# A change to a kernel

A Trainium2 kernel in raw Bass. Each change is traced through the code before it is run; then its result is given, and at the end why.

## The inputs

From the reference program:

~~~python
kernel_name = 'mk_pixart_resid_d2_seqx_r8_7bfd85'
~~~

The reference program's inputs, by name, type and shape:

~~~text
x: float32 [2, 512, 128]
cond_1024: float32 [2, 128]
ctx_1024: float32 [2, 154, 128]
mask_BxS_bf0: bool [2, 512]
mask_BxS2_bf0: bool [2, 154]
L0_xcond_n1_w: float32 [6, 256, 128]
L0_xcond_n1_b: float32 [6, 256]
L0_xcond_n2_w: float32 [6, 256, 128]
L0_xcond_n2_b: float32 [6, 256]
L0_xcond_n3_w: float32 [6, 256, 128]
L0_xcond_n3_b: float32 [6, 256]
L0_xcond_qkv_w: float32 [6, 384, 128]
L0_xcond_so_w: float32 [6, 128, 128]
L0_xcond_cq_w: float32 [6, 128, 128]
L0_xcond_ck_w: float32 [6, 128, 128]
L0_xcond_cv_w: float32 [6, 128, 128]
L0_xcond_co_w: float32 [6, 128, 128]
L0_xcond_f1_w: float32 [6, 512, 128]
L0_xcond_f1_b: float32 [6, 512]
L0_xcond_f2_w: float32 [6, 128, 512]
L0_xcond_f2_b: float32 [6, 128]
L0_ffn_ln_gamma: float32 [128]
L0_ffn_ln_beta: float32 [128]
L0_ffn_gate_w: float32 [8, 128]
L0_ffn_w1: float32 [8, 256, 128]
L0_ffn_w2: float32 [8, 128, 256]
L1_xcond_W_att: float32 [256, 128]
L1_xcond_V_att: float32 [128, 1]
L1_xcond_Wi: float32 [256, 384]
L1_xcond_Uh: float32 [128, 384]
L1_xcond_b: float32 [384]
L1_ffn_gate_w: float32 [128, 8]
L1_ffn_sh_gate: float32 [128, 256]
L1_ffn_sh_up: float32 [128, 256]
L1_ffn_sh_down: float32 [256, 128]
L1_ffn_rt_gate: float32 [8, 128, 256]
L1_ffn_rt_up: float32 [8, 128, 256]
L1_ffn_rt_down: float32 [8, 256, 128]
~~~

## The kernel

This version passes the check below. Parts that the changes do not touch are left out, as marked.

~~~python
from contextlib import ExitStack
import numpy as np
import concourse.bass as bass
from concourse import mybir
FP32 = mybir.dt.float32
BF16 = mybir.dt.bfloat16
ALU = mybir.AluOpType
ACT = mybir.ActivationFunctionType
AX = mybir.AxisListType
P = 128
B, S, S2, D = 2, 512, 154, 128
NL, H, HD = 6, 16, 8
DFF = 512
NE, FE = 8, 256
EPS = 1e-5
NT = B * S // P
TB = S // P
TAIL = 32
SC = P + TAIL
NEG = -1.0e30
ONES = float(np.array([0x3F803F80], np.uint32).view(np.float32)[0])
SCALE = 1.0 / float(np.sqrt(np.float32(HD)))
# ... lines 23 to 37 stand in the diff
ITEMS = [(0, "k", 0), (1, "q", 0), (1, "k", 0), (2, "q", 1), (2, "k", 1), (3, "q", 0), (4, "q", 1)]
ITEM_L = len(ITEMS)
RD_L, RD_AT = 7, [1, 3, 5, 6, 7]
# ... lines 41 to 47 stand in the diff
    ctx = ExitStack()
    with ctx:
        def sb(name, shape, dt=FP32):
            return ctx.enter_context(nc.sbuf_tensor(name, shape, dt))
        def sem(name):
            return ctx.enter_context(nc.semaphore(name))
        bank = [ctx.enter_context(nc.psum_tensor(f"bank{i}", [P, 512], FP32)) for i in range(8)]
        scratch = nc.dram_tensor("stack_scratch", (2, NSLOT, P, 2, S), BF16, kind="Internal").ap()
        ident = sb("ident", [P, P])
# ... lines 57 to 61 left out
        XN = sb("XN", [P, NT, D])
        XT = sb("XT", [P, B * S])
        condT = sb("condT", [P, B])
        ctxT = sb("ctxT", [P, B, SC])
# ... lines 66 to 69 left out
        stacks = sb("stacks", [P, 2, H * B * S // 2])
# ... lines 71 to 73 left out
        AD = sb("AD", [P, NL, 3, 2, B])
        ADL = sb("ADL", [P, 3, 2, B])
        WA = sb("WA", [P, 12 * D])
# ... lines 77 to 96 stand in the diff
        mask_raw = mask_words.bitcast(mybir.dt.uint8)
        orec = sb("orec", [P, 2, UH, TB])
        att = sb("att", [P, NT, D])
        attT = XT
        HL = share[:, 0:4 * B * S].rearrange("p (n t) -> p n t", t=S)
        H0 = stacks[:, :, :].rearrange("p a n -> p (a n)").rearrange("p (n t) -> p n t", t=S)
        HT = stacks[:, :, :].rearrange("p a n -> p (a n)")[:, 0:(2 * NE + 2) * S].rearrange("p (n t) -> p n t", t=S)
        RT = att[:, :, :].rearrange("p t d -> p (t d)")
        sg = PTT
        gb = sb("gb", [P, 2])
        mg = sb("mg", [P, 2, NE])
# ... lines 108 to 120 stand in the diff
        th = work[:, KB:2 * KB].rearrange("p (b s) -> p b s", b=B)
        ex = work[:, 2 * KB:3 * KB].rearrange("p (b s) -> p b s", b=B)
        EW = work[:, 3 * KB:6 * KB].rearrange("p (b g s) -> p b g s", b=B, g=3)
        prod = work[:, 6 * KB:9 * KB].rearrange("p (g b s) -> p g b s", b=B, g=3)
# ... lines 125 to 145 left out
        small_in = sem("small_in")
        scan_in = sem("scan_in")
        expert_in = sem("expert_in")
        expert2_in = sem("expert2_in")
        wa_in, wf_in = sem("wa_in"), sem("wf_in")
        const_ready, stack_ones = sem("const_ready"), sem("stack_ones")
        mask_ready, mask_dma = sem("mask_ready"), sem("mask_dma")
        ad_ps, ad_ready, adl_ready = sem("ad_ps"), sem("ad_ready"), sem("adl_ready")
        dve_step = sem("dve_step")
        pool_step = sem("pool_step")
        ln_st, ln_rs, ln_xn = sem("ln_st"), sem("ln_rs"), sem("ln_xn")
        tp_ps, xt_ready = sem("tp_ps"), sem("xt_ready")
        qk_ps, rot_done, hi_done, r1_done, mid_done, lo_done = [
            sem(n) for n in ("qk_ps", "rot_done", "hi_done", "r1_done", "mid_done", "lo_done")]
# ... lines 160 to 166 stand in the diff
        out_done, x_done = sem("out_done"), sem("x_done")
        rt_ready, rt_step, rt_exp, lg_ps = [sem(n) for n in ("rt_ready", "rt_step", "rt_exp", "lg_ps")]
        up_ps, up_ready, hid_ready, down_ps, weighed = [sem(n) for n in ("up_ps", "up_ready", "hid_ready", "down_ps", "weighed")]
        ep_ps, ep_ready, gx_ps, gx_ready, gx_zero, gs_ready, ho_ready, ho_ps = [
            sem(n) for n in ("ep_ps", "ep_ready", "gx_ps", "gx_ready", "gx_zero", "gs_ready", "ho_ready", "ho_ps")]
        u_ps, u_ready, h_new, gate_ps, hb_ready = [sem(n) for n in ("u_ps", "u_ready", "h_new", "gate_ps", "hb_ready")]
        th_ready, score_ps, max_ready, ex_ready = [[sem(f"{n}{b}") for b in range(B)]
                                                   for n in ("th_ready", "score_ps", "max_ready", "ex_ready")]
        dot_ready = [sem(f"dot_ready{g}") for g in range(3)]
        erec_ready, r_scaled, r_pre, r_ready, z_scaled, z_pre, z_ready = [
            sem(n) for n in ("erec_ready", "r_scaled", "r_pre", "r_ready", "z_scaled", "z_pre", "z_ready")]
        hh_ready, q_ready, ca_ready, c_pre, c_ready, zt_ready, omz_ready, zh_ready, hz_ready = [
            sem(n) for n in ("hh_ready", "q_ready", "ca_ready", "c_pre", "c_ready", "zt_ready", "omz_ready", "zh_ready", "hz_ready")]
        apart_dve, apart_pe, apart_sp = sem("apart_dve"), sem("apart_pe"), sem("apart_sp")
        block = ctx.enter_context(nc.Block())
        NSMALL = 10
        def wcol(k):
            return WA[:, k * D:(k + 1) * D]
# ... lines 185 to 190 stand in the diff
            nc.gpsimd.memset(GX[:, :, 3, :], 0.0)
            nc.gpsimd.memset(GX[:, S:S + U, 0:3, :], 0.0).then_inc(gx_zero, 1)
            inverse_root(LN0 + 3)
# ... lines 194 to 202 left out
                    g.wait_ge(hb_ready, blk * U + (k + 1) * half_u)
                    nc.gpsimd.tensor_copy(GS[:, k * half_u:(k + 1) * half_u, :, :],
                                          GX[:, bass.ds(blk * U + (U + k * half_u), half_u), :, :]).then_inc(gs_ready, 1)
            inverse_root(LN0 + 4)
        def post_scalar(act, turned):
            turned(TP0)
            for b in range(B):
                act.wait_ge(tp_ps, TP0 + B + b + 1)
                nc.scalar.activation(RT[:, b * S:(b + 1) * S], bank[b][:, :], ACT.Identity, scale=gb[:, 0:1],
                                     bias=gb[:, 1:2]).then_inc(rt_ready, 1)
            act.wait_ge(rt_step, 1)
            nc.scalar.activation(lg[:, 2, :, :], lg[:, 1, :, :], ACT.Exp).then_inc(rt_exp, 1)
# ... lines 215 to 219 left out
            nc.scalar.copy(EP, bank[0][:, 0:B * S2].rearrange("p (b s) -> p b s", b=B)).then_inc(ep_ready, 1)
            for b in range(B):
                nc.scalar.copy(EW[:, b, :, :], bank[1 + 6 * b][:, 0:3 * S2].rearrange("p (g s) -> p g s", g=3)).then_inc(ep_ready, 1)
            for n in range(3 * B):
                b, gate = n // 3, n % 3
                act.wait_ge(gx_ps, n + 1)
                nc.scalar.activation(GX[:, 0:S, gate, b], bank[2 + n % 5][:, :], ACT.Identity,
                                     bias=sbias[:, gate:gate + 1]).then_inc(gx_ready, 1)
# ... lines 228 to 246 left out
            for b in range(B):
                act.wait_ge(tp_ps, TP0 + 4 * B + b + 1)
                nc.scalar.copy(RT[:, b * S:(b + 1) * S], bank[b][:, :]).then_inc(rt_ready, 1)
# ... lines 250 to 254 left out
        def post_vector(v, link, run_norm):
# ... lines 256 to 266 left out
            def weigh(n_experts, comb, done):
                groups = -(-n_experts // 4)
                for j in range(NT):
                    for q in range(groups):
                        v.wait_ge(down_ps, done + j * groups + q + 1)
                        for e in range(4 * q, min(4 * q + 4, n_experts)):
                            src = bank[6 + (j * groups + q) % 2][:, (e % 4) * D:(e % 4 + 1) * D]
# ... lines 274 to 282 left out
            v.wait_ge(ln_xn, XN0 + NT)
# ... lines 284 to 287 left out
            V.tensor_tensor(lg[:, 1, :, :], lg[:, 0, :, :], wide(small[:, 0, :]), ALU.subtract).then_inc(rt_step, 1)
# ... lines 289 to 291 left out
            link(V.tensor_tensor(lg[:, 3, :, :], lg[:, 2, :, :], wide(small[:, 2, :]), ALU.mult))
            first_greatest(lg[:, 3, :, :], small[:, 3, :], lg[:, 4, :, :], small[:, 4, :], lg[:, 5, :, :])
            link(V.scalar_tensor_tensor(out=lg[:, 6, :, :], in0=lg[:, 5, :, :], scalar=-2.0, in1=lg[:, 3, :, :],
                                        op0=ALU.mult, op1=ALU.add))
            first_greatest(lg[:, 6, :, :], small[:, 5, :], lg[:, 7, :, :], small[:, 6, :], lg[:, 8, :, :])
            link(V.tensor_tensor(lg[:, 5, :, :], lg[:, 5, :, :], lg[:, 8, :, :], ALU.add))
# ... lines 298 to 304 stand in the diff
            weigh(NE, lg[:, 9, :, :], 0)
            run_norm(XI, XN, LN0 + 3)
            scan_vector(v)
            for b in range(B):
                v.wait_ge(ho_ps, b + 1)
                x = XI[:, TB * b:TB * (b + 1), :]
                link(V.tensor_tensor(x, x, bank[b][:, :].rearrange("p (t d) -> p t d", t=TB), ALU.add))
# ... lines 312 to 318 left out
            for j in range(NT):
                V.tensor_scalar(Y[:, j, :], XN[:, j, :], small[:, 3, j:j + 1], None, ALU.mult).then_inc(ln_xn, 1)
            for b in range(B):
                for n in range(b * N1, (b + 1) * N1):
                    v.wait_ge(up_ready, B * N0 + n + 1)
                    if n == N1:
                        v.wait_ge(down_ps, 2 * NT + 3 * TB)
                    V.tensor_tensor(HT[:, n % N1, :], sg[:, n % 2, :], bank[3 + 2 * (n % 2)][:, :], ALU.mult).then_inc(hid_ready, 1)
                for j in range(TB * b, TB * (b + 1)):
                    for q in range(3):
                        v.wait_ge(down_ps, 2 * NT + j * 3 + q + 1)
                        for e in range(4 * q, min(4 * q + 4, NE + 1)):
                            src = bank[6 + (j * 3 + q) % 2][:, (e % 4) * D:(e % 4 + 1) * D]
# ... lines 332 to 339 left out
        def scan_vector(v):
# ... lines 341 to 343 left out
            with v.Fori(0, S // U) as blk:
                for k in range(U):
                    n = blk * U + (k + 1)
                    before = HR[:, (k - 1) % U, :]
                    def dot(gate, b, scale):
                        V.scalar_tensor_tensor(out=prod[:, gate, b, :], in0=ex[:, b, :], scalar=scale, in1=EW[:, b, gate, :],
                                               op0=ALU.mult, op1=ALU.mult, accum_out=gr[:, gate, b:b + 1]).then_inc(dot_ready[gate], 1)
# ... lines 351 to 353 left out
                    V.tensor_scalar(hhalf[:, :], before, 0.5, None, ALU.mult).then_inc(hh_ready, 1)
                    for b in range(B):
                        v.wait_ge(score_ps[b], n)
                        V.tensor_reduce(nm[:, b:b + 1], bank[b][:, 0:S2], AX.X, ALU.max, negate=True).then_inc(max_ready[b], 1)
# ... lines 358 to 363 left out
                    TT(hb[:, :, :], bank[2][:, 0:4 * B].rearrange("p (g b) -> p g b", b=B), GS[:, k, :, :], ALU.add).then_inc(hb_ready, 1)
# ... lines 365 to 370 left out
                    TT(gr[:, 1, :], gr[:, 1, :], erec[:, :], ALU.mult).then_inc(r_scaled, 1)
# ... lines 372 to 374 left out
                    TT(gr[:, 1, :], gr[:, 1, :], hb[:, 1, :], ALU.add).then_inc(r_pre, 1)
# ... lines 376 to 401 left out
        def post_tensor(pe, turn):
            mm = nc.tensor.matmul
# ... lines 404 to 457 left out
            with pe.Fori(0, S // U) as blk:
                for k in range(U):
# ... lines 460 to 462 left out
                    mm(bank[3][:, 0:B], watt[:, 0, :], h, start=True, stop=True).then_inc(u_ps, 1)
                    mm(bank[2][:, 0:B], uh[:, 0:D], h, start=True, stop=True)
                    for b in range(B):
                        pe.wait_ge(th_ready[b], n)
                        mm(bank[b][:, 0:S2], vrep[:, :], th[:, b, :], start=True, stop=True).then_inc(score_ps[b], 1)
# ... lines 468 to 482 left out
            for b in range(B):
                for n in range(b * N1, (b + 1) * N1):
# ... lines 485 to 487 left out
                    cols = slice((c % 2) * P, (c % 2 + 1) * P)
                    src = (RT if c < 2 * NE else XT)[:, b * S:(b + 1) * S]
                    mm(bank[2 + 2 * (n % 2)][:, :], EWA[:, c // 2, cols], src, start=True, stop=True)
                    mm(bank[3 + 2 * (n % 2)][:, :], EWB[:, c // 2, cols], src, start=True, stop=True).then_inc(up_ps, 1)
# ... lines 492 to 494 left out
        def _(sp):
            for dst, src in ((XI[:, :, :], x_d.rearrange("b (t p) d -> p (b t) d", p=P)),
                             (ident[:, :], ident_d), (condT[:, :], cond_d), (rot[:, :, :], rot_d),
                             (ctxT[:, :, 0:S2], ctx_d.rearrange("b d s -> d b s")),
                             (rev[:, :, :], rev_d), (NW[:, :, :], nw_d), (NB[:, :, :], nb_d),
                             (mask_words[0:1, 0:B * S // 4], mask_d),
                             (mask_words[0:1, B * S // 4:(B * S + B * S2) // 4], mask2_d)):
                sp.dma_start(dst, src).then_inc(small_in, 16)
# ... lines 503 to 515 stand in the diff
                sp.sem_inc(apart_sp, 1)
                k0 = 0 if kinds[0][0] == "q" else 1
                for s in range(NSLOT):
                    if len(kinds) == 2:
                        src = parts[:, j, :, :, :].rearrange("p k c t -> p (k c) t")
                        step = 3 + K_PART[s] - Q_PART[s]
                        src = src[:, Q_PART[s]:Q_PART[s] + step + 1:step, 0:n]
                        dst = scratch[j, s, :, :, 0:n]
                    else:
                        src = parts[:, j, k0, (Q_PART, K_PART)[k0][s], 0:n]
                        dst = scratch[j, s, :, k0, 0:n]
                    sp.dma_start(dst, src).then_inc(stack_wr, 16)
                sp.wait_ge(stack_wr, (l * PARTS_L + i + 1) * NSLOT * 16)
                sp.sem_inc(apart_sp, 1)
                for kind, dst in kinds:
                    sp.dma_start(dst, scratch[j, :, :, 0 if kind == "q" else 1, 0:n].rearrange(
                        "s (d h) t -> (s d) h t", h=H)).then_inc(stack_rd, 16)
                sp.wait_ge(stack_rd, (l * RD_L + RD_AT[i]) * 16)
                sp.sem_inc(apart_sp, 1)
            def maxima(l, u):
                b, h0 = (u % NU) // (H // UH), UH * (u % (H // UH))
                sp.wait_ge(m_ready, (l * UNIT_L + u + 1) * 2)
                sp.sem_inc(apart_sp, 1)
# ... lines 539 to 541 left out
                sp.wait_ge(m_dma, (l * UNIT_L + u + 1) * 32)
                sp.sem_inc(apart_sp, 1)
            with sp.Fori(0, NL) as l:
                sp.wait_ge(ln_st, l * LN_L + 1)
                sp.sem_inc(apart_sp, 1)
                sp.dma_start(WA[:, :], wa_d[bass.ds(l, 1), :, :].rearrange("a p n -> p (a n)")).then_inc(wa_in, 16)
                sp.wait_ge(layer_done, l + 1)
# ... lines 549 to 565 stand in the diff
                sp.dma_start(dst, src).then_inc(expert_in, 16)
            for b in range(B):
                sp.wait_ge(x_done, b + 1)
                sp.dma_start(out_d[b].rearrange("(t p) d -> p t d", p=P), XI[:, TB * b:TB * (b + 1), :]).then_inc(out_done, 16)
# ... lines 570 to 586 stand in the diff
                nc.gpsimd.tensor_tensor(rstd[:, :], vpe[:, :], half[:, :], ALU.pow).then_inc(ln_rs, 1)
            inverse_root(1)
            g.wait_ge(ad_ready, 2)
# ... lines 590 to 597 left out
        def _(act):
# ... lines 599 to 605 left out
            with act.Fori(0, NL) as l:
                def item_cols(m):
                    i, kind, b = ITEMS[m]
                    return i % 2, 0 if kind == "q" else 1, B * SC if i == 0 else S
                def high(m):
                    j, k, n = item_cols(m)
                    act.wait_ge(rot_done, l * ITEM_L + m + 1)
                    if ITEMS[m][0] >= 2:
                        act.wait_ge(stack_wr, (l * PARTS_L + ITEMS[m][0] - 1) * NSLOT * 16)
                    nc.scalar.copy(parts[:, j, k, 0, 0:n], rF[:, m % 3, 0:n]).then_inc(hi_done, 1)
                def middle(m):
                    j, k, n = item_cols(m)
                    act.wait_ge(r1_done, l * ITEM_L + m + 1)
                    nc.scalar.copy(parts[:, j, k, 1, 0:n], rA[:, m % 3, 0:n]).then_inc(mid_done, 1)
# ... lines 620 to 631 left out
                nc.scalar.copy(VC[:, :, :, 0:HD], bank[6][:, 0:B * D].rearrange("p (b h d) -> p b h d", b=B, h=H)).then_inc(v_ready, 1)
# ... lines 633 to 639 left out
                def self_values(b):
                    act.wait_ge(v_ps, l * V_L + 3 + b)
                    nc.scalar.copy(VP[:, TB * b:TB * (b + 1), :, 0:HD],
                                   bank[6 + b][:, :].rearrange("p (t h d) -> p t h d", t=TB, h=H)).then_inc(v_ready, 1)
                rotations([0, 1, 2, 3, 4], {3: lambda: self_values(0)})
                self_values(1)
# ... lines 646 to 682 stand in the diff
                norm(1)
                rotations([5, 6])
                attention(1)
# ... lines 686 to 692 left out
        def _(v):
# ... lines 694 to 699 left out
            def layer_norm(src, dst):
# ... lines 701 to 707 left out
                V.tensor_scalar(vpe[:, :], mv[:, :, 1], EPS, None, ALU.add).then_inc(ln_st, 1)
                yield
                for j in range(NT):
                    V.tensor_scalar(dst[:, j, :], src[:, j, :], mv[:, j, 0:1], rstd[:, j:j + 1],
                                    ALU.subtract, ALU.mult).then_inc(ln_xn, 1)
                yield
            def run_norm(src, dst, n):
                steps = layer_norm(src, dst)
# ... lines 716 to 722 stand in the diff
            V.tensor_scalar(mask_row[0:1, 0:B * S], mask_raw[0:1, 0:B * S], NEG, None, ALU.mult).then_inc(mask_ready, 1)
            for b in range(B):
                V.tensor_scalar(mask_row[0:1, B * S + b * SC:B * S + b * SC + S2],
                                mask_raw[0:1, B * S + b * S2:B * S + (b + 1) * S2], NEG, None, ALU.mult).then_inc(mask_ready, 1)
# ... lines 727 to 731 left out
            V.tensor_scalar(ad[:, :, 0, :], ad[:, :, 0, :], 1.0, None, ALU.add).then_inc(ad_ready, 2)
            v.wait_ge(ln_xn, NT)
            v.sem_inc(layer_done, 1)
            before = chain["n"]
            with v.Fori(0, NL) as l:
                chain["base"] = l * DVE_L + before
                chain["n"] = 0
                def item_cols(m):
                    i, kind, b = ITEMS[m]
                    return i % 2, 0 if kind == "q" else 1, B * SC if i == 0 else S
                def rotate(m):
# ... lines 743 to 756 left out
                    V.tensor_tensor(rF[:, r, 0:n], rA[:, r, 0:n], rB[:, r, 0:n], ALU.add).then_inc(rot_done, 1)
                def residue(m):
# ... lines 759 to 761 left out
                    V.tensor_tensor(rA[:, m % 3, 0:n], rF[:, m % 3, 0:n], parts[:, j, k, 0, 0:n], ALU.subtract).then_inc(r1_done, 1)
# ... lines 763 to 773 left out
                            residue(ms[k - 1])
                        if k >= 2:
                            low(ms[k - 2])
# ... lines 777 to 791 stand in the diff
                                        orec[:, u % 2, :, :].unsqueeze(3).to_broadcast([P, UH, TB, HD]),
                                        ALU.mult).then_inc(att_ready, 1)
                    def maxima(u):
                        ku = kind * NU + u
# ... lines 796 to 806 stand in the diff
                            u, hl = slot // UH, slot % UH
                            if hl == 0 and kind * NU + u >= 2:
                                v.wait_ge(m_ps, l * UNIT_L + kind * NU + u - 1)
                            if kind == 0:
                                for qt in range(TB):
                                    n = TB * slot + qt
                                    v.wait_ge(s1_ps, l * S1_L + n + 1)
                                    V.tensor_reduce(nmax[:, u % 2, hl * TB + qt:hl * TB + qt + 1], bank[2 + n % 2][:, :],
                                                    AX.X, ALU.max, negate=True).then_inc(s1_max, 1)
                            else:
                                for qp in range(2):
                                    n = B * H * TB + 2 * slot + qp
                                    v.wait_ge(s1_ps, l * S1_L + n + 1)
# ... lines 820 to 828 stand in the diff
                run_norm(Y, XN, l * LN_L + 2)
                rotations([0, 1, 2, 3, 4])
                attention(0)
                run_norm(Y, XN, l * LN_L + 3)
                rotations([5, 6])
                attention(1)
                run_norm(Y, XN, l * LN_L + 4)
# ... lines 836 to 846 left out
        def _(pe):
            mm = nc.tensor.matmul
# ... lines 849 to 854 left out
            pe.wait_ge(const_ready, 2)
            pe.wait_ge(ad_ready, 2)
            def turn(src, xn_before, dst=bank, after=None):
                for b in range(B):
                    for t in range(TB):
                        j = TB * b + t
# ... lines 861 to 867 stand in the diff
                    c = 2 + 2 * (m % 2)
                    if m >= 2:
                        pe.wait_ge(rot_done, l * ITEM_L + m - 1)
                    n = B * SC if i == 0 else S
                    mm(bank[c][:, 0:n], wcol(pair[0]), src, start=True, stop=True)
                    mm(bank[c + 1][:, 0:n], wcol(pair[1]), src, start=True, stop=True).then_inc(qk_ps, 1)
                def attention(kind):
                    k_stack = KS if kind == 0 else KC
                    def first(j, i):
                        b, h = j // H, j % H
                        if kind == 0:
# ... lines 879 to 881 left out
                            mm(bank[2 + n % 2][:, :], QS[0:ROWS1, b, h, i * P:(i + 1) * P],
                               KS[0:ROWS1, b, h, :], start=True, stop=True).then_inc(s1_ps, 1)
                        else:
# ... lines 885 to 887 left out
                            ins = mm(bank[2 + n % 2][:, 256 * (i % 2):256 * (i % 2) + S2],
                                     QS[0:ROWS1, b, h, i * P:(i + 1) * P],
                                     KC[0:ROWS1, h, b * SC:b * SC + S2], start=True, stop=True)
                            if i % 2:
# ... lines 892 to 905 stand in the diff
                            if j % UH == 0:
                                pe.wait_ge(s2_exp, l * S2_L + n - 1)
# ... lines 908 to 979 stand in the diff
                project(0, (CK, CKR), ctxT[:, :, :].rearrange("p b s -> p (b s)"))
                for b in range(B):
                    ins = mm(bank[6][:, b * D:(b + 1) * D], ctxT[:, b, 0:P], wcol(CV), start=True, stop=True)
# ... lines 983 to 1037 left out
    return rot.reshape(P, 2, S), np.eye(P, dtype=np.float32), np.ascontiguousarray(rev)
def layout(a):
# ... lines 1040 to 1055 left out
    rot, ident, rev = tables()
# ... lines 1057 to 1085 left out
~~~

## The check

Each version is built for the chip and then run in the instruction-level simulator with its race detector on. The run must end, and the outputs must be finite and agree with the reference within bounds. A version can fail by a data race, a semaphore race, a deadlock, NaN or inf, wrong values, a read of memory that it has not written, or a refusal by the build. The simulator fills memory that was never written with NaN and refuses most reads of bytes that still belong to an earlier tile.

## Change 1, to the kernel above

~~~diff
--- before.py
+++ after.py
@@ -23,15 +23,18 @@
 Q_PART = [0, 1, 2, 0, 1, 0]
 K_PART = [0, 0, 0, 1, 1, 2]
 NSLOT = len(Q_PART)
-MASK_ROW = NSLOT * HD
-MAX_ROW = MASK_ROW + 1
-ROWS1 = MASK_ROW + 1
-ROWS2 = MAX_ROW + 2
+PROD = NSLOT * HD
+MASK_ROW = 64
+MAX_ROW = 96
+ROWS1 = MAX_ROW
 WQ, WQR, WK, WKR, WV, WO, CQ, CQR, CK, CKR, CV, CO = range(12)
-LEAD = 6
+LEAD = [6, 8]
 UH = 4
 NU = B * H // UH
 NPT = 3
+PT_AT = [0, 2, 5, 9]
+PT_TILES = 14
+HC = 32
 U = 32
 LN_L, XN_L, TP_L = 3, 3 * NT, 3 * B
 PARTS_L = 5
@@ -41,7 +44,8 @@
 S1_L = B * H * TB + B * H * 2
 S2_L = B * H * TB + B * H + NU
 V_L, VR_L, UNIT_L = 4, 7, 2 * NU
-PV_L = B * H + NU
+STEPS = B * H + TB - 1
+PV_L = STEPS + NU
 DVE_L = 35
 def build(nc, x_d, cond_d, ctx_d, mask_d, mask2_d, rot_d, ident_d, rev_d, nw_d, nb_d, wa_d, wf_d, f1b_d, f2b_d,
           gb_d, mg_d, w1_d, w2_d, watt_d, vatt_d, wi_d, uh_d, sb_d, rgate_d, eg_d, eu_d, ed_d, out_d):
@@ -77,20 +81,21 @@
         WF = sb("WF", [P, 2 * DFF])
         F1B = sb("F1B", [P, 4])
         F2B = sb("F2B", [P, D])
-        QS = stacks[0:ROWS2, 0, :].bitcast(BF16).rearrange("p (b h t) -> p b h t", b=B, h=H)
-        KS = stacks[0:ROWS2, 1, :].bitcast(BF16).rearrange("p (b h t) -> p b h t", b=B, h=H)
+        QS = stacks[0:P, 0, :].bitcast(BF16).rearrange("p (b h t) -> p b h t", b=B, h=H)
+        KS = stacks[0:P, 1, :].bitcast(BF16).rearrange("p (b h t) -> p b h t", b=B, h=H)
         cstack = sb("cstack", [P, H * B * SC // 2])
-        KC = cstack[0:ROWS2, :].bitcast(BF16).rearrange("p (h t) -> p h t", h=H)
+        KC = cstack[0:P, :].bitcast(BF16).rearrange("p (h t) -> p h t", h=H)
         parts = sb("parts", [P, 2, 2, 3, S], BF16)
         work = sb("work", [P, 9 * S])
         rA, rB, rF = [work[:, 3 * S * i:3 * S * (i + 1)].rearrange("p (r t) -> p r t", r=3) for i in range(3)]
         VP = sb("VP", [P, NT, H, HD + 1])
         VC = sb("VC", [P, B, H, HD + 1])
-        VT = sb("VT", [P, B, H // UH, UH, HD + 1])
+        VT = sb("VT", [P, B, H // UH, UH, HC])
         nmax = sb("nmax", [P, 2, UH * TB])
         mrow = sb("mrow", [UH * TB, 2, 2, P], BF16)
-        ring = sb("ring", [P, NPT * TB * S])
-        PT = ring[:, :].rearrange("p (n k q) -> p n k q", n=NPT, k=TB)
+        ring = sb("ring", [P, PT_TILES * S])
+        PT = ring[:, :].rearrange("p (n q) -> p n q", q=S)
+        OT = XN[:, :, :].rearrange("p (u t) d -> p u (t d)", u=2)
         PTT = sb("PTT", [P, 2, S])
         mask_row = PTT[0:1, :, :].rearrange("p a n -> p (a n)").bitcast(BF16)[:, 0:B * S + B * SC]
         mask_words = XN[0:1, :, :].rearrange("p a n -> p (a n)").bitcast(mybir.dt.int32)[:, 0:(B * S + B * S2) // 4]
@@ -108,13 +113,14 @@
         EWA = ring[:, 0:(NE + 1) * FE].rearrange("p (e f) -> p e f", f=FE)
         EWB = ring[:, (NE + 1) * FE:2 * (NE + 1) * FE].rearrange("p (e f) -> p e f", f=FE)
         EWD = cstack[:, 0:2 * (NE + 1) * D].rearrange("p (n d) -> p n d", d=D)
-        lg = sb("lg", [P, 10, NT, NE])
+        lg = work[:, 9 * B * S2:9 * B * S2 + 10 * NT * NE].rearrange("p (n t e) -> p n t e", n=10, t=NT)
         small = sb("small", [P, 8, NT])
-        watt = sb("watt", [P, 2, D])
+        late = parts[:, :, :, :, :].rearrange("p j k c t -> p (j k c t)").bitcast(FP32)
+        watt = late[:, 0:2 * D].rearrange("p (k d) -> p k d", k=2)
         vatt = sb("vatt", [P, 1])
         vrep = sb("vrep", [P, P])
-        wi = sb("wi", [P, 2, 3 * D])
-        uh = sb("uh", [P, 3 * D])
+        wi = late[:, 2 * D:8 * D].rearrange("p (k d) -> p k d", k=2)
+        uh = late[:, 8 * D:11 * D]
         sbias = sb("sbias", [P, 3])
         KB = B * S2
         EP = work[:, 0:KB].rearrange("p (b s) -> p b s", b=B)
@@ -160,7 +166,8 @@
         stack_wr, stack_rd = sem("stack_wr"), sem("stack_rd")
         v_ps, v_ready = sem("v_ps"), sem("v_ready")
         s1_ps, s1_max, m_ps, m_ready, m_dma = [sem(n) for n in ("s1_ps", "s1_max", "m_ps", "m_ready", "m_dma")]
-        s2_ps, s2_exp, pv_done, att_ready = [sem(n) for n in ("s2_ps", "s2_exp", "pv_done", "att_ready")]
+        s2_ps, s2_exp, pv_done, ot_ready, ot_ps, att_ready = [
+            sem(n) for n in ("s2_ps", "s2_exp", "pv_done", "ot_ready", "ot_ps", "att_ready")]
         at_ps, at_ready, pr_ps, x_ready = [sem(n) for n in ("at_ps", "at_ready", "pr_ps", "x_ready")]
         f1_ps, h_ready, f2_ps = [sem(n) for n in ("f1_ps", "h_ready", "f2_ps")]
         layer_done = sem("layer_done")
@@ -185,6 +192,12 @@
         LN0, XN0, TP0 = 1 + NL * LN_L, NT * (1 + NL * LN_L), NL * TP_L
         N0 = 2 * NE
         N1 = 2 * (NE + 1)
+        ATTENDED = B * H + 2
+        def slots(kind):
+            return B * H + LEAD[kind] + (6 if kind == 0 else 3)
+        def evacuated(kind, slot):
+            u4 = slot - LEAD[kind] - (UH + TB if kind == 0 else UH + 1)
+            return u4 // UH if u4 >= 0 and u4 % UH == 0 and u4 // UH < NU else None
         def post_gpsimd(g, inverse_root):
             inverse_root(LN0 + 1)
             inverse_root(LN0 + 2)
@@ -298,7 +311,7 @@
             link(V.tensor_tensor(lg[:, 9, :, :], lg[:, 5, :, :], lg[:, 3, :, :], ALU.mult))
             v.wait_ge(scan_in, 16 * 7)
             V.tensor_copy(vrep[:, :], vatt[:, 0:1].to_broadcast([P, P]))
-            V.tensor_scalar(uh[:, :], uh[:, :], 0.5, None, ALU.mult)
+            V.tensor_scalar(uh, uh, 0.5, None, ALU.mult)
             V.tensor_scalar(wi[:, :, 0:2 * D], wi[:, :, 0:2 * D], 0.5, None, ALU.mult)
             V.tensor_scalar(sbias[:, 0:2], sbias[:, 0:2], 0.5, None, ALU.mult)
             V.tensor_copy(HR[:, U - 1, :], condT[:, :]).then_inc(h_new, 1)
@@ -503,13 +516,11 @@
             sp.wait_ge(mask_ready, 3)
             sp.wait_ge(const_ready, 1)
             sp.wait_ge(stack_ones, 1)
-            for h in range(H):
-                for b in range(B):
-                    sp.dma_start(KS[MASK_ROW:MASK_ROW + 1, b, h, :], mask_row[0:1, b * S:(b + 1) * S]).then_inc(mask_dma, 16)
-                sp.dma_start(KC[MASK_ROW:MASK_ROW + 1, h, :], mask_row[0:1, B * S:]).then_inc(mask_dma, 16)
-            for dst, src in ((gb[:, :], gb_d), (mg[:, :, :], mg_d), (watt[:, :, :], watt_d), (vatt[:, :], vatt_d),
-                             (wi[:, :, :], wi_d), (uh[:, :], uh_d), (sbias[:, :], sb_d)):
-                sp.dma_start(dst, src).then_inc(scan_in, 16)
+            for b in range(B):
+                sp.dma_start(KS[MASK_ROW:MASK_ROW + 1, b, :, :],
+                             mask_row[0:1, b * S:(b + 1) * S].unsqueeze(1).to_broadcast([1, H, S])).then_inc(mask_dma, 16)
+            sp.dma_start(KC[MASK_ROW:MASK_ROW + 1, :, :],
+                         mask_row[0:1, B * S:].unsqueeze(1).to_broadcast([1, H, B * SC])).then_inc(mask_dma, 16)
             def stack(l, i, n, kinds):
                 j = i % 2
                 sp.wait_ge(lo_done, l * ITEM_L + RD_AT[i])
@@ -549,17 +560,20 @@
                 sp.sem_inc(apart_sp, 1)
                 for dst, src in ((WF, wf_d), (F1B, f1b_d), (F2B, f2b_d)):
                     sp.dma_start(dst[:, :], src[bass.ds(l, 1), :, :].rearrange("a p n -> p (a n)")).then_inc(wf_in, 16)
-                stack(l, 0, B * SC, [("k", KC[0:MASK_ROW, :, :])])
+                stack(l, 0, B * SC, [("k", KC[0:PROD, :, :])])
                 for b in range(B):
-                    stack(l, 1 + b, S, [("q", QS[0:MASK_ROW, b, :, :]), ("k", KS[0:MASK_ROW, b, :, :])])
+                    stack(l, 1 + b, S, [("q", QS[0:PROD, b, :, :]), ("k", KS[0:PROD, b, :, :])])
                 for u in range(NU):
                     maxima(l, u)
                 for b in range(B):
-                    stack(l, 3 + b, S, [("q", QS[0:MASK_ROW, b, :, :])])
+                    stack(l, 3 + b, S, [("q", QS[0:PROD, b, :, :])])
                 for u in range(NU, 2 * NU):
                     maxima(l, u)
             sp.wait_ge(layer_done, NL + 1)
             sp.dma_start(EWA[:, 0:NE, :], w1_d).then_inc(expert_in, 16)
+            for dst, src in ((gb[:, :], gb_d), (mg[:, :, :], mg_d), (watt[:, :, :], watt_d), (vatt[:, :], vatt_d),
+                             (wi[:, :, :], wi_d), (uh, uh_d), (sbias[:, :], sb_d)):
+                sp.dma_start(dst, src).then_inc(scan_in, 16)
             sp.dma_start(EWD[:, 0:2 * NE, :], w2_d).then_inc(expert_in, 16)
             sp.wait_ge(down_ps, 2 * NT)
             for dst, src in ((EWA, eg_d), (EWB, eu_d), (EWD, ed_d)):
@@ -570,17 +584,22 @@
             sp.wait_ge(out_done, 16 * B)
         @block.gpsimd
         def _(g):
-            nc.gpsimd.memset(cstack[0:ROWS2, :], ONES)
-            nc.gpsimd.memset(stacks[0:ROWS2, 0, :], ONES).then_inc(const_ready, 1)
+            done = {"n": 0}
+            def settled(ins):
+                done["n"] += 1
+                ins.then_inc(pool_step, 1)
+                g.wait_ge(pool_step, done["n"])
+            settled(nc.gpsimd.memset(stacks[MASK_ROW:MAX_ROW, 0, :], ONES))
+            settled(nc.gpsimd.memset(stacks[MAX_ROW:P, 0, :], 0.0))
+            settled(nc.gpsimd.memset(cstack[MAX_ROW:P, :], ONES))
+            settled(nc.gpsimd.memset(cstack[0:MAX_ROW, :], 0.0))
             nc.gpsimd.memset(half[:, :], -0.5)
             nc.gpsimd.memset(VP[:, :, :, :], 1.0)
             nc.gpsimd.memset(VC[:, :, :, :], 1.0)
-            nc.gpsimd.memset(VT[:, :, :, :, :], 0.0).then_inc(pool_step, 1)
-            g.wait_ge(pool_step, 1)
+            settled(nc.gpsimd.memset(VT[:, :, :, :, :], 0.0))
             for r in range(UH):
-                nc.gpsimd.memset(VT[TAIL * r:TAIL * (r + 1), :, :, r, HD:HD + 1], 1.0).then_inc(pool_step, 1)
-                g.wait_ge(pool_step, r + 2)
-            nc.gpsimd.memset(ctxT[:, :, S2:SC], 0.0).then_inc(const_ready, 1)
+                settled(nc.gpsimd.memset(VT[TAIL * r:TAIL * (r + 1), :, :, r, HD:HD + 1], 1.0))
+            nc.gpsimd.memset(ctxT[:, :, S2:SC], 0.0).then_inc(const_ready, 2)
             g.wait_ge(const_ready, 2)
             def inverse_root(n):
                 g.wait_ge(ln_st, n)
@@ -646,37 +665,43 @@
                 def attention(kind):
                     def attended(b):
                         act.wait_ge(at_ps, l * 2 * B + kind * B + b + 1)
-                        nc.scalar.copy(attT[:, b * S:(b + 1) * S], bank[b][:, :]).then_inc(at_ready, 1)
-                    for slot in range(B * H + LEAD + 3):
-                        j = slot - LEAD
-                        if slot == 26:
+                        nc.scalar.copy(attT[:, b * S:(b + 1) * S], bank[1 - b][:, :]).then_inc(at_ready, 1)
+                    for slot in range(slots(kind)):
+                        j = slot - LEAD[kind]
+                        u = evacuated(kind, slot)
+                        if u is not None:
+                            ku = kind * NU + u
+                            act.wait_ge(pv_done, l * PV_L + (UH * u + UH + TB - 1 if kind == 0 else STEPS + u + 1))
+                            if ku >= 2:
+                                act.wait_ge(ot_ps, l * UNIT_L + ku - 1)
+                            nc.scalar.copy(OT[:, u % 2, :], bank[6 + u % 2][:, :]).then_inc(ot_ready, 1)
+                        if slot == ATTENDED + 1:
                             attended(0)
                         if not 0 <= j < B * H:
                             continue
-                        head = kind * B * H + j
                         u = j // UH
                         if kind == 0:
                             for kc in range(TB):
                                 act.wait_ge(s2_ps, l * S2_L + TB * j + kc + 1)
-                                if kc == 0 and head >= NPT:
-                                    act.wait_ge(pv_done, l * PV_L + head - NPT + 1)
-                                nc.scalar.activation(PT[:, j % NPT, kc, :], bank[4 + kc % 2][:, :], ACT.Exp,
+                                if kc == 0 and j >= 2:
+                                    act.wait_ge(pv_done, l * PV_L + j - 1)
+                                nc.scalar.activation(PT[:, PT_AT[kc] + j % (kc + 2), :], bank[4 + kc % 2][:, :], ACT.Exp,
                                                      scale=SCALE).then_inc(s2_exp, 1)
                         else:
                             base = B * H * TB + (UH + 1) * u
                             if j % UH == 0:
                                 act.wait_ge(s2_ps, l * S2_L + base + 1)
                                 if u >= 2:
-                                    act.wait_ge(pv_done, l * PV_L + B * H + u - 1)
+                                    act.wait_ge(pv_done, l * PV_L + STEPS + u - 1)
                                 nc.scalar.activation(PTT[:, u % 2, :], bank[4 + base % 2][:, :], ACT.Exp,
                                                      scale=SCALE).then_inc(s2_exp, 1)
                             n = base + 1 + j % UH
                             act.wait_ge(s2_ps, l * S2_L + n + 1)
                             if u >= NPT:
-                                act.wait_ge(pv_done, l * PV_L + B * H + u - NPT + 1)
+                                act.wait_ge(pv_done, l * PV_L + STEPS + u - NPT + 1)
                             else:
-                                act.wait_ge(pv_done, l * PV_L + B * H)
-                            nc.scalar.activation(PT[:, u % NPT, j % UH, :], bank[4 + n % 2][:, :], ACT.Exp,
+                                act.wait_ge(pv_done, l * PV_L + STEPS)
+                            nc.scalar.activation(PT[:, u % NPT * UH + j % UH, :], bank[4 + n % 2][:, :], ACT.Exp,
                                                  scale=SCALE).then_inc(s2_exp, 1)
                     attended(1)
                 attention(0)
@@ -716,7 +741,9 @@
                 next(steps)
                 v.wait_ge(ln_rs, n)
                 next(steps)
-            V.memset(stacks[0:ROWS2, 1, :], ONES).then_inc(stack_ones, 1)
+            V.memset(stacks[32:MASK_ROW, 0, :], 0.0)
+            V.memset(stacks[0:MAX_ROW, 1, :], 0.0)
+            V.memset(stacks[MAX_ROW:P, 1, :], ONES).then_inc(stack_ones, 1)
             v.wait_ge(small_in, 16 * NSMALL)
             v.wait_ge(const_ready, 2)
             link(V.memset(mask_row[:, :], NEG))
@@ -777,15 +804,13 @@
                 def update(kind, b):
                     v.wait_ge(pr_ps, l * 2 * B + kind * B + b + 1)
                     y = Y[:, TB * b:TB * (b + 1), :]
-                    ins = V.tensor_tensor(y, y, bank[b][:, :].rearrange("p (t d) -> p t d", t=TB), ALU.add)
-                    return ins
+                    return V.tensor_tensor(y, y, bank[1 - b][:, :].rearrange("p (t d) -> p t d", t=TB), ALU.add)
                 def attention(kind):
                     def normalise(u):
                         ku = kind * NU + u
                         b, h0 = u // (H // UH), UH * (u % (H // UH))
-                        v.wait_ge(pv_done, l * PV_L + (UH * (u + 1) if kind == 0 else B * H + u + 1))
-                        o = bank[6 + u % 2][:, 0:UH * TB * (HD + 1)].rearrange(
-                            "p (h t c) -> p h t c", h=UH, t=TB)
+                        v.wait_ge(ot_ps, l * UNIT_L + ku + 1)
+                        o = bank[0][:, :].rearrange("p (t h c) -> p h t c", h=UH, t=TB)
                         link(V.reciprocal(orec[:, u % 2, :, :], o[:, :, :, HD]))
                         V.tensor_tensor(att[:, TB * b:TB * (b + 1), h0 * HD:(h0 + UH) * HD].rearrange("p t (h d) -> p h t d", h=UH),
                                         o[:, :, :, 0:HD],
@@ -796,11 +821,11 @@
                         v.wait_ge(m_ps, l * UNIT_L + ku + 1)
                         if ku >= 2:
                             v.wait_ge(m_dma, (l * UNIT_L + ku - 1) * 32)
-                        m = bank[6 + u % 2][0:UH * TB, 256:256 + P]
+                        m = bank[1][0:UH * TB, 0:P]
                         V.tensor_copy(mrow[:, u % 2, 0, :], m).then_inc(m_ready, 1)
                         v.wait_ge(m_ready, (l * UNIT_L + ku) * 2 + 1)
                         V.tensor_tensor(mrow[:, u % 2, 1, :], m, mrow[:, u % 2, 0, :], ALU.subtract).then_inc(m_ready, 1)
-                    for slot in range(B * H + LEAD + 3):
+                    for slot in range(slots(kind)):
                         if slot >= 5 and slot % UH == 5 % UH and (slot - 5) // UH < NU:
                             maxima((slot - 5) // UH)
                         if slot < B * H:
@@ -820,9 +845,10 @@
                                     V.tensor_reduce(nmax[:, u % 2, hl * TB + 2 * qp:hl * TB + 2 * qp + 2],
                                                     bank[2 + n % 2][:, :].rearrange("p (t k) -> p t k", t=2)[:, :, 0:S2],
                                                     AX.X, ALU.max, negate=True).then_inc(s1_max, 1)
-                        if slot >= 11 and slot % UH == 11 % UH:
-                            normalise((slot - 11) // UH)
-                        if slot == 28:
+                        u = evacuated(kind, slot - 1)
+                        if u is not None:
+                            normalise(u)
+                        if slot == ATTENDED + 2:
                             update(kind, 0).then_inc(x_ready, 1)
                     link(update(kind, 1))
                     v.wait_ge(x_ready, l * 2 + kind + 1)
@@ -861,7 +887,7 @@
                         pe.wait_ge(ln_xn, xn_before + j + 1)
                         ins = nc.tensor.transpose(bank[b][:, t * P:(t + 1) * P], src[:, j, :], ident[:, :])
                     ins.then_inc(tp_ps, 1)
-            pe.wait_ge(mask_dma, 48 * H)
+            pe.wait_ge(mask_dma, 48)
             with pe.Fori(0, NL) as l:
                 def project(m, pair, src):
                     i, kind, b = ITEMS[m]
@@ -892,14 +918,14 @@
                                 ins.then_inc(s1_ps, 1)
                     def second(j, i):
                         b, h, u = j // H, j % H, j // UH
-                        q = QS[0:ROWS2, b, h, :]
+                        q = QS[0:P, b, h, :]
                         if j % UH == 0 and i == 0:
                             pe.wait_ge(m_dma, (l * UNIT_L + kind * NU + u + 1) * 32)
                         if kind == 0:
                             n = TB * j + i
                             if n >= 2:
                                 pe.wait_ge(s2_exp, l * S2_L + n - 1)
-                            mm(bank[4 + n % 2][:, :], KS[0:ROWS2, b, h, i * P:(i + 1) * P], q,
+                            mm(bank[4 + n % 2][:, :], KS[0:P, b, h, i * P:(i + 1) * P], q,
                                start=True, stop=True).then_inc(s2_ps, 1)
                         elif i == 0:
                             n = B * H * TB + (UH + 1) * u
@@ -908,72 +934,85 @@
                                 pe.sem_inc(apart_pe, 1)
                                 for hl in range(UH):
                                     ins = mm(bank[4 + n % 2][TAIL * hl:TAIL * (hl + 1), :],
-                                             KC[0:ROWS2, h + hl, b * SC + P:(b + 1) * SC],
-                                             QS[0:ROWS2, b, h + hl, :], start=True, stop=True)
+                                             KC[0:P, h + hl, b * SC + P:(b + 1) * SC],
+                                             QS[0:P, b, h + hl, :], start=True, stop=True)
                                 ins.then_inc(s2_ps, 1)
                             n += 1 + j % UH
                             pe.wait_ge(s2_exp, l * S2_L + n - 1)
-                            mm(bank[4 + n % 2][:, :], KC[0:ROWS2, h, b * SC:b * SC + P], q,
+                            mm(bank[4 + n % 2][:, :], KC[0:P, h, b * SC:b * SC + P], q,
                                start=True, stop=True).then_inc(s2_ps, 1)
-                    def values(j, qt):
-                        b, h, u, hl = j // H, j % H, j // UH, j % UH
+                    def bank_free(u):
+                        if kind * NU + u >= 2:
+                            pe.wait_ge(ot_ready, l * UNIT_L + kind * NU + u - 1)
+                    def values_self(step):
+                        pairs = [(step - kc, kc) for kc in range(TB) if 0 <= step - kc < B * H]
+                        if step % UH == 0 and step < B * H:
+                            bank_free(step // UH)
+                        pe.wait_ge(s2_exp, l * S2_L + max(TB * j + kc for j, kc in pairs) + 1)
+                        for j, kc in pairs:
+                            hl = j % UH
+                            ins = mm(bank[6 + j // UH % 2][HC * hl:HC * hl + HD + 1, :], VP[:, TB * (j // H) + kc, j % H, :],
+                                     PT[:, PT_AT[kc] + j % (kc + 2), :], start=(kc == 0), stop=(kc == TB - 1))
+                        ins.then_inc(pv_done, 1)
+                    def values_cross(u):
+                        b, g = u // (H // UH), u % (H // UH)
+                        bank_free(u)
+                        pe.wait_ge(s2_exp, l * S2_L + B * H * TB + (UH + 1) * (u + 1))
+                        mm(bank[6 + u % 2][:, :], VT[:, b, g, :, :].rearrange("p r c -> p (r c)"), PTT[:, u % 2, :],
+                           start=True, stop=False)
+                        for r in range(UH):
+                            ins = mm(bank[6 + u % 2][HC * r:HC * r + HD + 1, :], VC[:, b, UH * g + r, :],
+                                     PT[:, u % NPT * UH + r, :], start=False, stop=True)
+                        ins.then_inc(pv_done, 1)
+                    def turn_values(u):
                         ku = kind * NU + u
-                        cols = slice(qt * P, (qt + 1) * P)
-                        o = bank[6 + u % 2][:, 0:UH * TB * (HD + 1)].rearrange("p (h t c) -> p h t c", h=UH, t=TB)
-                        if kind == 0:
-                            if qt == 0:
-                                if hl == 0:
-                                    pe.wait_ge(m_ready, (l * UNIT_L + ku + 1) * 2)
-                                pe.wait_ge(s2_exp, l * S2_L + TB * (j + 1))
-                            for kc in range(TB):
-                                ins = mm(o[:, hl, qt, :], PT[:, j % NPT, kc, cols], VP[:, TB * b + kc, h, :],
-                                         start=(kc == 0), stop=(kc == TB - 1))
-                            if qt == TB - 1:
-                                ins.then_inc(pv_done, 1)
-                        elif hl == UH - 1:
-                            if qt == 0:
-                                pe.wait_ge(m_ready, (l * UNIT_L + ku + 1) * 2)
-                                pe.wait_ge(s2_exp, l * S2_L + B * H * TB + (UH + 1) * (u + 1))
-                            mm(o[:, :, qt, :], PTT[:, u % 2, cols], VT[:, b, u % (H // UH), :, :], start=True, stop=False)
-                            for r in range(UH):
-                                ins = mm(o[:, r, qt, :], PT[:, u % NPT, r, cols], VC[:, b, h - hl + r, :],
-                                         start=False, stop=(r == UH - 1))
-                            if qt == TB - 1:
-                                ins.then_inc(pv_done, 1)
+                        pe.wait_ge(ot_ready, l * UNIT_L + ku + 1)
+                        if ku >= 1:
+                            pe.wait_ge(att_ready, l * UNIT_L + ku)
+                        for t in range(TB):
+                            ins = nc.tensor.transpose(bank[0][:, t * P:(t + 1) * P], OT[:, u % 2, t * P:(t + 1) * P], ident[:, :])
+                        ins.then_inc(ot_ps, 1)
                     def attended(b):
                         pe.wait_ge(att_ready, l * UNIT_L + kind * NU + (b + 1) * (H // UH))
+                        if b == 0:
+                            pe.wait_ge(m_ready, (l * UNIT_L + (kind + 1) * NU) * 2)
                         for t in range(TB):
-                            ins = nc.tensor.transpose(bank[b][:, t * P:(t + 1) * P], att[:, TB * b + t, :], ident[:, :])
+                            ins = nc.tensor.transpose(bank[1 - b][:, t * P:(t + 1) * P], att[:, TB * b + t, :], ident[:, :])
                         ins.then_inc(at_ps, 1)
                     def output(b):
                         pe.wait_ge(at_ready, l * 2 * B + kind * B + b + 1)
                         for t in range(TB):
-                            ins = mm(bank[b][:, t * P:(t + 1) * P], attT[:, b * S + t * P:b * S + (t + 1) * P],
+                            ins = mm(bank[1 - b][:, t * P:(t + 1) * P], attT[:, b * S + t * P:b * S + (t + 1) * P],
                                      wcol(WO if kind == 0 else CO), start=True, stop=True)
                         ins.then_inc(pr_ps, 1)
-                    for slot in range(B * H + LEAD + 3):
-                        if slot == 25:
+                    for slot in range(slots(kind)):
+                        if slot == ATTENDED:
                             attended(0)
-                        if slot == 27:
+                        if slot == ATTENDED + 1:
                             output(0)
+                        j = slot - LEAD[kind]
                         for i in range(TB):
                             if slot < B * H:
                                 if i == 0 and slot % H == 0:
                                     at = RD_AT[(1 if kind == 0 else 3) + slot // H]
                                     pe.wait_ge(stack_rd, (l * RD_L + at) * 16)
                                 first(slot, i)
-                            if 0 <= slot - LEAD < B * H:
-                                second(slot - LEAD, i)
-                            if 0 <= slot - LEAD - 1 < B * H:
-                                values(slot - LEAD - 1, i)
+                            if 0 <= j < B * H:
+                                second(j, i)
+                        if kind == 0 and 1 <= j <= STEPS:
+                            values_self(j - 1)
+                        if kind == 1 and j >= UH and j % UH == 0 and j // UH <= NU:
+                            values_cross(j // UH - 1)
                         if slot >= UH and slot % UH == 0 and slot // UH <= NU:
                             u = slot // UH - 1
                             ku = kind * NU + u
                             pe.wait_ge(s1_max, l * S1_L + (TB * UH * (u + 1) if kind == 0 else B * H * TB + 2 * UH * (u + 1)))
-                            if ku >= 2:
-                                pe.wait_ge(att_ready, l * UNIT_L + ku - 1)
-                            nc.tensor.transpose(bank[6 + u % 2][0:UH * TB, 256:256 + P], nmax[:, u % 2, :],
-                                                ident[:, :]).then_inc(m_ps, 1)
+                            if ku >= 1:
+                                pe.wait_ge(m_ready, (l * UNIT_L + ku) * 2)
+                            nc.tensor.transpose(bank[1][0:UH * TB, 0:P], nmax[:, u % 2, :], ident[:, :]).then_inc(m_ps, 1)
+                        u = evacuated(kind, slot)
+                        if u is not None:
+                            turn_values(u)
                     attended(1)
                     output(1)
                 pe.wait_ge(wa_in, (l + 1) * 16)
~~~

### Trace

1. Hunks, in order.
 - Constants: `PROD`=48, `MASK_ROW`=64, `MAX_ROW`=96, `ROWS1`=96, `LEAD`=[6,8], `PT_AT`, `STEPS`=35, `PV_L`=43.
 - Buffers: QS/KS/KC take 128 rows; VT pads to `HC`=32; ring becomes 14 tiles; OT aliases XN; lg moves into `work`; watt, wi and uh move into `parts`.
 - Semaphores `ot_ready` and `ot_ps`, plus helpers `slots` and `evacuated`.
 - SP: three broadcast mask DMAs; `scan_in` loads move after the layers.
 - Pool and DVE memsets change.
 - Scalar evacuates banks 6/7 into OT; PE transposes OT to bank 0; maxima move to bank 1; attended/output/update use `bank[1 - b]`.

2. Space. Ring grows from 6144 to 7168 floats (+4096 B) and VT by 2·4·4·23·4 = 2944 B. Removed: lg 2560, watt 1024, wi 3072, uh 1536 = 8192 B. The net is −1152 B.

3. Aliases. lg covers work 2772..3412; `prod` ends at 9·KB = 2772 and work has 4608 floats. `late` needs 11·128 = 1408 of 3072 floats. EWA and EWB need 4608 of 7168, and EWD 2304 of 2560. All fit.

4. Are all 128 stack rows defined? QS: rows 0–47 by the stack DMA, 32–63 zeroed by DVE, 64–95 ones, 96–127 zero with the maxima. KS: 0–95 zero, then products and mask row 64; 96–127 ones. KC matches. In the product, row 64 gives 1·mask, rows 65–95 give 1·0, and the maximum rows give m·1 while the other tail rows give 0·1. `first` stops at row 95, so no maximum leaks in. Lines 539-541, the maxima DMAs, are left out. Memset starts 0, 32, 64 and 96 stay on quadrants.

5. Do initial writes precede use? SP waits `stack_ones` after the last DVE memset; VectorE is FIFO. Pool's stack memsets are each followed by `g.wait_ge(pool_step, done["n"])`, and `const_ready` rises by 2 on the last. PE waits `mask_dma` 48: three DMAs of 16. Sources [1,16,512] and [1,16,320] match KS and KC row shapes, and a DMA source may repeat.

6. PT reuse. Chunk kc has kc+2 tiles: ranges 0–1, 2–4, 5–8, 9–13. Chunk kc of head j is read at step j+kc; its tile is rewritten by head J=j+kc+2, needing step J−2, hence count J−1. The code waits `l * PV_L + j - 1` at kc=0. J=2 waits 1; J=17 waits 16; J=31 waits 30. The wait covers every chunk.

7. `values_self`. Step 0 reads (0,0) after `s2_exp` 1. Step 17 reads (17,0),(16,1),(15,2),(14,3), after 69. Step 34 reads (31,3), after 128. Could four open accumulation groups in one bank clear each other? Heads of one unit sit at partitions 0, 32, 64, 96. The Trainium skill's PSUM page says `first_mm` clears the bank on written quadrants only, and groups in different quadrants are independent. Head 4 goes to bank 7; head 8 returns to bank 6 at step 8, where `bank_free(2)` requires `ot_ready` 1.

8. Evacuation reads 128 partitions although self values write only 9 of every 32. Is that a NaN read? `self_values` reads `bank[6 + b][:, :]` whole in the same layer, so both banks hold finite data. Stale rows become columns 9–31 of each head group after the transpose; `o[:, :, :, 0:HD]` and column HD skip them.

9. Self slots. Unit 0: its last step is 6, PE slot 13; `evacuated` gives 14; Scalar waits pv_done 7. Unit 4: step 22, slot 29, evacuation 30, count 23. Unit 7: step 34, slot 41, evacuation 42, normalise 43; `slots(0)`=44. PE waits `ot_ready` at the end of the evacuation slot, while Scalar issues the copy at its start; `bank_free(u+2)` comes one slot later. DVE normalises afterwards, and the next `turn_values` waits `att_ready`. No cycle.

10. Cross slots. `values_cross(0)` is at slot 12, evacuation 13, normalise 14; unit 4 at 28/29/30; unit 7 at 40/41/42, with 43 slots. `s2_exp` for unit 0 is 128+5, produced by slot 11. PTT unit 2 waits STEPS+1, cross(0). PT unit 3 waits STEPS+1, freeing unit 0's four tiles. pv_done totals 35+8=43.

11. Cross accumulation. The VT matmul covers 128 output rows with start=True; four start=False matmuls add 9 rows in each quadrant, where bits are set. Only VT's zero padding fills the rest. The old code also left some columns without a stop.

12. Bank 1. The unit u transpose at PE slot 4(u+1) waits `m_ready` for ku−1; `maxima(7)` is at DVE slot 33. `attended(0)` at 34 waits `m_ready` for all units before overwriting bank 1. Its values need normalise(3), slot 27 or 26. Scalar copies at 35, output follows on `at_ready`, DVE updates at 36. `attended(1)` takes bank 0 only after all eight `att_ready`. These waits separate the readers from the writers.

13. OT against XN. Scalar's first OT write follows its own copy of the transposes that read XN. OT half u%2 is rewritten after `ot_ps` ku−1, meaning unit ku−2. The next norm writes XN after normalise(7), itself after `ot_ps`. Ordering holds at both ends.

14. Layout. A transposed tile has columns 32h+c, and bank 0 is viewed as `(t h c)` with h=4, t=4, c=32, matching att's head and time axes. `orec` keeps its shape.

15. Moved loads. SP issues them after `layer_done` NL+1, when its own `stack_wr` waits have freed `parts`. DVE waits `scan_in` 112 before scaling uh and wi, seven DMAs. Does Scalar's gb read, or PE's mg read, wait? The printed `post_scalar` has no such wait, and its caller (686-692), the Scalar preamble (599-605) and PE lines 404-457 are left out. A preamble wait would hang, a later wait would pass; the printed lines do not decide it.

16. Forecast: every traced count closes. The riskiest printed access is the full read of banks 6/7, closed by `self_values` reading `bank[6 + b][:, :]` whole in the same layer. The residual doubt is the unprinted `scan_in` waits, with a hang as the main alternative. A pass is expected.

Verdict before the run: it passes the check (chance of passing: 73 in 100).

### Result

The version failed with a data race.

~~~text
RaceCondition: Single-core race (core 0)
READ(gb) without proper synchronization with prior op WRITE(gb) that updates scan_in to 16, but this READ only waited on scan_in >= 0. The prior op is SDMA packets on HWDGE queue of SP (qSPDynamicHW) engines 0,1,2,3,4,5,6,7,8,9,10,11,12,13,14,15 (#452 on engine 0).
Prior Instruction I-422 :  SP DMACopy out=[dt.float32@gb_set:[[2, 128], [1, 2]]] in=[dt.float32@in_gb_set:[[2, 128], [1, 2]]] queue=qSPDynamicHW mode=Copy oob_is_err=True cce_op=AluOpType.bypass single_packet=False ant_dge_precooked=True  update:S[scan_in]+=16
Current Instruction I-1649 : ACT Activation wait:S[tp_ps]>=39 out=[dt.float32@att_set:[[1024, 128], [1, 512]]] in=[dt.float32@bank0_set:[[512, 128], [1, 512]], dt.float32@gb_set+1:[[2, 128], [1, 1]], dt.float32@gb_set:[[2, 128], [1, 1]], 0] func=ActivationFunctionType.Identity  update:S[rt_ready]++1
~~~

## Trying a fix

The message sets SP's load of `gb`, which raises `scan_in` to 16, against Scalar's read of `gb`, which waited on `scan_in >= 0`. The read's `tp_ps>=39` is TP0 + B + b + 1 = 36 + 2 + 0 + 1, so it is the first `RT` activation in `post_scalar`. The change moved the seven loads behind `layer_done` NL+1. The early loads were likely ordered through waits on later DMAs of the same queue; now Scalar can pass `tp_ps` with `gb` in flight. Step 15 named the read but left it open. Scalar needs all seven loads, 16 * 7, because a smaller count may come from other loads. Waiting before the first `rt_ready` likely also covers PE's `mg` and `watt` reads, whose waits are left out; DVE already waits for 112.

~~~diff
--- before.py
+++ after.py
@@ -220,4 +220,5 @@
         def post_scalar(act, turned):
             turned(TP0)
+            act.wait_ge(scan_in, 16 * 7)
             for b in range(B):
                 act.wait_ge(tp_ps, TP0 + B + b + 1)
~~~

Seven loads of 16 give exactly 112, so both `gb` reads follow every load. SP issues the loads after the last layer's `layer_done`, before its own wait on `down_ps`, so Scalar's wait closes no cycle. No space or count changes. The remaining risk is a PE read of `mg` or `watt` that does not follow `rt_ready`, or another fault of the large change that this race hid. Chance of passing: 84 in 100.

The patched version passed the check.

The pass confirms that Scalar's `gb` read lacked a wait and that 16 * 7 closes it without a deadlock. The patch cures the fault, though the patched version was not run on a chip. The `RT` activations now also wait for the six other loads, although they read only `gb` of the seven. That PE's `mg` and `watt` reads are covered through `rt_ready` stays a guess at left-out lines.

## Why change 1 failed

ACT's `tp_ps` wait before the `gb` read counts transposes, and the message shows that nothing ordered this read after the moved load. Before the change, the likely cover was ACT's `stack_wr` waits in `high`: the Trainium skill's DMA page says a semaphore increment lands only after every earlier write from that SDMA engine. A chip could be harmed too: the same page says only the full increment shows that data has landed, so ACT could read `gb` too early. Not run on a chip.

The trace in hindsight. Step 15 reached the place and let it go. It asked "Does Scalar's gb read, or PE's mg read, wait?", stated that "The printed `post_scalar` has no such wait", and then treated the matter as undecided, with a hang as the main alternative. It named no data race. The forecast thereby leaned on a wait that no printed line shows, and step 16 named the full read of banks 6/7 as the riskiest printed access.

The trace also did not ask what the move removed. Before it, the transfers that ACT's `act.wait_ge(stack_wr, ...)` in `high` waits for followed the `gb` load on the same SP queue; after it, no `stack_wr` transfer follows.

Its point that DVE waits for 112 is true but does not help ACT. DVE reaches that wait after it raises `rt_step`, and ACT reads `gb` before its own `act.wait_ge(rt_step, 1)`. With one wait added on Scalar the patched version passed, so the traced space, tile and slot counts, which the patch left alone, met no objection from the check.

To carry over. When a DMA load is moved later on the SP queue, list every engine that reads its destination and find what orders the read after the load: the engine's own wait for the full count on the load's semaphore, a wait on the full count of a later transfer of the same queue on the same SDMA engines, or a wait on work of another engine that itself comes after such a wait. Include readers that were covered only by waits on later transfers of the same queue.
